# A change to a kernel

A Trainium2 kernel in Tile for eight cores. Each change is traced through the code before it is run; then its result is given, and at the end why.

## The inputs

From the reference program:

~~~python
kernel_name = 'mk_seq_postln_d1_jaxref_r4_cd425a'
~~~

The reference program's inputs, by name, type and shape, before any split over the cores:

~~~text
L0_attn_x: bfloat16 [8, 512, 256]
L0_attn_ln_w: bfloat16 [2, 256]
L0_attn_ln_b: bfloat16 [2, 256]
L0_attn_in_proj_w: bfloat16 [2, 1160, 256]
L0_attn_conv_w: bfloat16 [2, 640, 4]
L0_attn_conv_b: bfloat16 [2, 640]
L0_attn_dt_bias: bfloat16 [2, 8]
L0_attn_A_log: bfloat16 [2, 8]
L0_attn_D: bfloat16 [2, 8]
L0_attn_rms_w: bfloat16 [2, 512]
L0_attn_out_proj_w: bfloat16 [2, 256, 512]
L0_ffn_gate_w: bfloat16 [256, 8]
L0_ffn_gate_b: bfloat16 [8]
L0_ffn_w1: bfloat16 [8, 256, 2048]
L0_ffn_b1: bfloat16 [8, 2048]
L0_ffn_w2: bfloat16 [8, 1024, 256]
L0_ffn_b2: bfloat16 [8, 256]
~~~

## The kernel

This version passes the check below.

~~~python
import concourse.bass as bass
from concourse import mybir
F32 = mybir.dt.float32
F16 = mybir.dt.float16
BF16 = mybir.dt.bfloat16
ALU = mybir.AluOpType
ACT = mybir.ActivationFunctionType
EPS = 1e-5
CAP = 192
def input_shard_spec():
    return {"L0_attn_x": (("core_a", "core_b", "hbm"), None, None)}
def kernel(tc, ins, outs):
    nc = tc.nc
    V, S, G, T = nc.vector, nc.scalar, nc.gpsimd, nc.tensor
    out = outs[0]
    P = 128
    x_d = ins["L0_attn_x"]
    from contextlib import ExitStack
    with ExitStack() as es:
        cst = es.enter_context(tc.sbuf_pool(name="cst", bufs=1))
        sm = es.enter_context(tc.sbuf_pool(name="sm", bufs=2))
        aes = ExitStack()
        aw = aes.enter_context(tc.sbuf_pool(name="aw", bufs=1))
        wk2 = aes.enter_context(tc.sbuf_pool(name="wk2", bufs=2))
        wk3 = aes.enter_context(tc.sbuf_pool(name="wk3", bufs=3))
        psM = aes.enter_context(tc.psum_pool(name="psM", bufs=5))
        psS = aes.enter_context(tc.psum_pool(name="psS", bufs=1))
        xb = cst.tile([P, 4, 256], BF16, name="xb")
        nc.sync.dma_start(xb[:], x_d[0].rearrange("(c p) d -> p c d", p=P))
        wn, wdt, won = [], [], []
        for l in range(2):
            wn.append(aw.tile([P, 9, 256], BF16, name=f"wn{l}"))
            wdt.append(aw.tile([8, 256], BF16, name=f"wdt{l}"))
            won.append(aw.tile([P, 2, 512], BF16, name=f"won{l}"))
        rows = aw.tile([26, P], BF16, name="rows")
        cwr = aw.tile([10, 512], BF16, name="cwr")
        dtbr = aw.tile([1, 16], BF16, name="dtbr")
        AD = aw.tile([P, 2, 16], BF16, name="AD")
        def load_w(l):
            w_d = ins["L0_attn_in_proj_w"]
            nc.sync.dma_start(wn[l][:, 4:9, :], w_d[l, 512:1152, :].rearrange("(j p) d -> p j d", p=P))
            nc.sync.dma_start(wdt[l][:], w_d[l, 1152:1160, :])
            nc.sync.dma_start(wn[l][:, 0:4, :], w_d[l, 0:512, :].rearrange("(j p) d -> p j d", p=P))
            nc.sync.dma_start(won[l][:], ins["L0_attn_out_proj_w"][l].rearrange("(j p) d -> p j d", p=P))
        nc.scalar.dma_start(rows[10:14, :], ins["L0_attn_ln_w"][:, :].rearrange("l (j p) -> (l j) p", p=P))
        nc.scalar.dma_start(rows[14:18, :], ins["L0_attn_ln_b"][:, :].rearrange("l (j p) -> (l j) p", p=P))
        nc.scalar.dma_start(rows[0:10, :], ins["L0_attn_conv_b"][:, :].rearrange("l (j p) -> (l j) p", p=P))
        nc.scalar.dma_start(rows[18:26, :], ins["L0_attn_rms_w"][:, :].rearrange("l (j p) -> (l j) p", p=P))
        nc.gpsimd.dma_start(cwr[:], ins["L0_attn_conv_w"][:, :, :].rearrange("l (j p) k -> (l j) (p k)", p=P))
        load_w(0)
        nc.gpsimd.dma_start(dtbr[:], ins["L0_attn_dt_bias"][:, :].rearrange("(o l) h -> o (l h)", o=1))
        nc.gpsimd.dma_start(AD[:, 0, :], ins["L0_attn_A_log"][:, :].flatten().partition_broadcast(P))
        nc.gpsimd.dma_start(AD[:, 1, :], ins["L0_attn_D"][:, :].flatten().partition_broadcast(P))
        load_w(1)
        gwb = cst.tile([P, 2, 8], BF16, name="gwb")
        nc.sync.dma_start(gwb[:], ins["L0_ffn_gate_w"][:, :].rearrange("(k p) e -> p k e", p=P))
        gbb = cst.tile([1, 8], BF16, name="gbb")
        nc.sync.dma_start(gbb[:], ins["L0_ffn_gate_b"][:].rearrange("(o e) -> o e", o=1))
        b1b = cst.tile([P, P], BF16, name="b1b")
        nc.sync.dma_start(b1b[:], ins["L0_ffn_b1"][:, :].rearrange("e (j p) -> (e j) p", p=P))
        b2b = cst.tile([8, 256], BF16, name="b2b")
        nc.sync.dma_start(b2b[:], ins["L0_ffn_b2"][:, :])
        w1s, w2s = [], []
        def load_expert(e, pool):
            w = pool.tile([P, 2, 2048], BF16, name=f"w1_{e}")
            nc.sync.dma_start(w[:], ins["L0_ffn_w1"][e].rearrange("(k p) f -> p k f", p=P))
            w1s.append(w)
            w = pool.tile([P, 8, 256], BF16, name=f"w2_{e}")
            nc.sync.dma_start(w[:], ins["L0_ffn_w2"][e].rearrange("(k p) f -> p k f", p=P))
            w2s.append(w)
        for e in range(6):
            load_expert(e, cst)
        nc.scalar.preload_act_table_set("natural_log_exp_and_others")
        ones = cst.tile([P, P], F16, name="ones")
        V.memset(ones[:], 1.0)
        nhalf = cst.tile([P, 4], F32, name="nhalf")
        V.memset(nhalf[:], -0.5)
        epsT = cst.tile([P, 1], F32, name="epsT")
        V.memset(epsT[:], EPS)
        def sel(nm, op, pat, base, cm, dt=F16):
            t = cst.tile([P, P], dt, name=nm)
            G.affine_select(out=t[:], in_=ones[:], pattern=pat, compare_op=op, fill=0.0, base=base, channel_multiplier=cm)
            return t
        identb = sel("identb", ALU.is_equal, [[-1, P]], 0, 1, BF16)
        ident = sel("ident", ALU.is_equal, [[-1, P]], 0, 1)
        tri_inc = sel("tri_inc", ALU.is_ge, [[1, P]], 0, -1)
        tri_gt = sel("tri_gt", ALU.is_gt, [[-1, P]], 0, 1)
        tri_lt = sel("tri_lt", ALU.is_gt, [[1, P]], 0, -1)
        iotai = cst.tile([P, CAP], mybir.dt.int32, name="iotai")
        G.iota(iotai[:], pattern=[[1, CAP]], base=1, channel_multiplier=0)
        iota = cst.tile([P, CAP], F16, name="iota")
        G.tensor_copy(iota[:], iotai[:])
        gw = cst.tile([P, 2, 8], F16, name="gw")
        G.tensor_copy(gw[:], gwb[:])
        b1 = cst.tile([P, 8, 16], F32, name="b1")
        b2 = cst.tile([8, 256], F16, name="b2")
        G.tensor_copy(b2[:], b2b[:])
        vec = aw.tile([P, 26], F32, name="vec")
        cwf = aw.tile([P, 4, 10], F32, name="cwf")
        Aneg = aw.tile([P, 16], F32, name="Aneg")
        Dp = aw.tile([P, 2, 4], F32, name="Dp")
        BTs = []
        for i in range(2):
            t = aw.tile([P, 256], F16, name=f"BT{i}")
            V.memset(t[64:128, :], 0.0)
            BTs.append(t)
        pres = []
        for l in range(2):
            t = aw.tile([P, 5, 516], F16, name=f"pre{l}")
            V.memset(t[:, :, 0:4], 0.0)
            pres.append(t)
        WT = [aw.tile([P, 2, 1160], F16, name=f"WT{l}") for l in range(2)]
        WoT = [aw.tile([P, 4, 256], F16, name=f"WoT{l}") for l in range(2)]
        dconv = [aw.tile([P, 5, 4, P], F16, name=f"dconv{l}") for l in range(2)]
        dD = [aw.tile([P, 4, P], F16, name=f"dD{l}") for l in range(2)]
        def prep_vec():
            ps = psM.tile([P, 26], BF16, name="mm", tag="mm")
            T.transpose(ps[:], rows[:], identb[0:26, 0:26])
            V.tensor_copy(vec[:], ps[:])
        def prep_cw():
            ps = psM.tile([P, 4, 10], BF16, name="mm", tag="mm")
            for k in range(4):
                T.transpose(ps[:, k, :], cwr[:].rearrange("r (p k) -> r k p", k=4)[:, k, :], identb[0:10, 0:10])
            V.tensor_copy(cwf[:], ps[:])
        def prep_b1():
            ps = psM.tile([P, P], BF16, name="mm", tag="mm")
            T.transpose(ps[:], b1b[:], identb[:])
            V.tensor_copy(b1[:].rearrange("p e j -> p (e j)"), ps[:])
        def prep_AD():
            S.activation(Aneg[:], AD[:, 0, :], ACT.Exp)
            G.tensor_scalar(Aneg[:], Aneg[:], -1.0, None, ALU.mult)
            for l in range(2):
                for hh in range(2):
                    G.tensor_copy(Dp[64 * hh:64 * hh + 64, l, :], AD[64 * hh:64 * hh + 64, 1, :].rearrange("p (l q two) -> p l q two", l=2, two=2)[:, l, :, hh])
        def prep_xbc(l):
            for k in range(2):
                ps = psM.tile([P, 5, P], BF16, name="mm", tag="mm")
                for j in range(5):
                    T.transpose(ps[:, j, :], wn[l][:, 4 + j, k * P:(k + 1) * P], identb[:])
                S.copy(WT[l][:, k, 512:1152], ps[:].rearrange("p a b -> p (a b)"))
            ps = psM.tile([P, 2, 8], BF16, name="mm", tag="mm")
            for k in range(2):
                T.transpose(ps[:, k, :], wdt[l][:, k * P:(k + 1) * P], identb[0:8, 0:8])
            S.copy(WT[l][:, :, 1152:1160], ps[:])
        def prep_z(l):
            for k in range(2):
                ps = psM.tile([P, 4, P], BF16, name="mm", tag="mm")
                for j in range(4):
                    T.transpose(ps[:, j, :], wn[l][:, j, k * P:(k + 1) * P], identb[:])
                S.copy(WT[l][:, k, 0:512], ps[:].rearrange("p a b -> p (a b)"))
        def prep_o(l):
            ps = psM.tile([P, 4, 256], BF16, name="mm", tag="mm")
            for j in range(4):
                for m in range(2):
                    T.transpose(ps[:, j, m * P:(m + 1) * P], won[l][:, m, j * P:(j + 1) * P], identb[:])
            for j in range(4):
                V.tensor_scalar(WoT[l][:, j, :], ps[:, j, :], vec[:, 18 + 4 * l + j:19 + 4 * l + j], None, ALU.mult)
        def prep_dconv(l, eng):
            for j in (4, 0, 1, 2, 3):
                for k in range(4):
                    eng.tensor_scalar(dconv[l][:, j, k, :], ident[:], cwf[:, k, 5 * l + j:5 * l + j + 1], None, ALU.mult)
        def prep_dD(l, eng):
            for j in range(4):
                eng.tensor_scalar(dD[l][:, j, :], ident[:], Dp[:, l, j:j + 1], None, ALU.mult)
        hn = [cst.tile([P, 4, 256], F32, name=f"hn{l}") for l in range(2)]
        hx = cst.tile([P, 4, 256], F32, name="hx")
        hs = [xb, hn[0]]
        res = [xb, hx]
        x1h = cst.tile([P, 4, 256], F16, name="x1h")
        x1T = cst.tile([P, 2, 512], F16, name="x1T")
        Ps0 = cst.tile([P, 4, 2 * CAP], F16, name="Ps0")
        gmv = cst.tile([P, 4, 2], F32, name="gmv")
        grs = cst.tile([P, 4], F32, name="grs")
        lg = cst.tile([P, 4, 8], F32, name="lg")
        m8 = cst.tile([P, 4, 8], F32, name="m8")
        mk = cst.tile([P, 4, 8], F16, name="mk")
        posm = cst.tile([P, 4, 8], F32, name="posm")
        st = {}
        def ln2(src, c0, dst, tag):
            bs = sm.tile([P, 2, 6], F32, name="bs" + tag)
            mv = sm.tile([P, 2, 2], F32, name="mv" + tag)
            rs = sm.tile([P, 2], F32, name="rs" + tag)
            for c in range(2):
                V.bn_stats(bs[:, c, :], src[:, c0 + c, :])
                V.bn_aggr(mv[:, c, :], bs[:, c, :])
            S.activation(rs[:], mv[:, :, 1], ACT.Ln, bias=epsT[:])
            S.activation(rs[:], rs[:], ACT.Exp, scale=-0.5)
            for c in range(2):
                V.tensor_scalar(dst(c), src[:, c0 + c, :], mv[:, c, 0:1], rs[:, c:c + 1], ALU.subtract, ALU.mult)
        def A_steps(l, g):
            D = st[(l, g)] = {}
            c0 = 2 * g
            def a0():
                u = D["u"] = wk2.tile([P, 2, 256], F16, name="u")
                ln2(hs[l], c0, lambda c: u[:, c, :], "a")
            def a1():
                uT = D["uT"] = wk2.tile([P, 2, 256], F16, name="uT")
                ps = psM.tile([P, 2, 2, P], F16, name="mm", tag="mm")
                for k in range(2):
                    for c in range(2):
                        T.transpose(ps[:, k, c, :], D["u"][:, c, k * P:(k + 1) * P], ident[:])
                for k in range(2):
                    V.tensor_scalar(uT[:, k, :], ps[:, k].rearrange("p c t -> p (c t)"), vec[:, 10 + 2 * l + k:11 + 2 * l + k], vec[:, 14 + 2 * l + k:15 + 2 * l + k], ALU.mult, ALU.add)
            def a2():
                ps = psS.tile([P, 2, 8], F32, name="sm", tag="sm")
                for c in range(2):
                    T.matmul(ps[:, c, :], ones[0:1, :], dtbr[:, 8 * l:8 * l + 8], start=(c == 0), stop=False, skip_group_check=True)
                    for k in range(2):
                        T.matmul(ps[:, c, :], D["uT"][:, k, c * P:(c + 1) * P], WT[l][:, k, 1152:1160], start=False, stop=(k == 1), skip_group_check=True)
                ab = sm.tile([P, 2, 8], F32, name="ab")
                S.activation(ab[:], ps[:], ACT.Abs)
                S.activation(ab[:], ab[:], ACT.Exp, scale=-1.0)
                S.activation(ab[:], ab[:], ACT.Ln, bias=1.0)
                dt = D["dt"] = wk2.tile([P, 2, 8], F32, name="dt")
                V.scalar_tensor_tensor(dt[:], ps[:], 0.0, ab[:], ALU.max, ALU.add)
                dA = sm.tile([P, 2, 8], F32, name="dA")
                V.tensor_tensor(dA[:], dt[:], Aneg[:, 8 * l:8 * l + 8].unsqueeze(1).broadcast_to([P, 2, 8]), ALU.mult)
                dAh = D["dAh"] = wk2.tile([P, 2, 8], F16, name="dAh")
                V.tensor_scalar(dAh[:], dA[:], -30000.0, None, ALU.max)
                Wt = D["Wt"] = [wk3.tile([P, 8, P], F16, name="Wt") for _ in range(2)]
                for c in range(2):
                    for eng, o in ((V, slice(0, 4)), (G, slice(4, 8))):
                        eng.tensor_tensor(Wt[c][:, o], tri_inc[:].unsqueeze(1).broadcast_to([P, 4, P]),
                                          dAh[:, c, o].unsqueeze(2).broadcast_to([P, 4, P]), ALU.mult)
            def a3(js):
                def f():
                    ps = psM.tile([P, 2, 256], F32, name="mm", tag="mm")
                    n = len(js)
                    for i, j in enumerate(js):
                        for k in range(2):
                            T.matmul(ps[:, i, :], WT[l][:, k, 512 + j * P:512 + (j + 1) * P], D["uT"][:, k, :], start=(i == 0 and k == 0), stop=(k == 1), skip_group_check=True)
                    (S.copy if js[0] == 0 else V.tensor_copy)(pres[l][:, js[0]:js[0] + n, 4 + 256 * g:260 + 256 * g], ps[:, 0:n, :])
                return f
            def a4():
                ps = psS.tile([P, 2, 8], F32, name="sm", tag="sm")
                T.matmul(ps[:].rearrange("p c h -> p (c h)"), tri_gt[:], D["dAh"][:].rearrange("p c h -> p (c h)"), start=True, stop=True)
                de = D["de"] = wk2.tile([P, 2, 8], F16, name="de")
                S.activation(de[:], ps[:], ACT.Exp)
                D["L"] = [wk3.tile([P, 8, P], F16, name="L") for _ in range(2)]
                D["E"] = wk2.tile([P, 2, 4, P], F16, name="E")
                D["El"] = wk2.tile([P, 2, 4, 1], F32, name="El")
            def a5(c, q):
                def f():
                    ps = psM.tile([P, 4, P], F32, name="mm", tag="mm")
                    T.matmul(ps[:], tri_gt[:], D["Wt"][c][:, 4 * q:4 * q + 4, :], start=True, stop=True)
                    S.activation(D["L"][c][:, 4 * q:4 * q + 4, :], ps[:], ACT.Exp)
                return f
            def a5e(c):
                def f():
                    ps = psM.tile([P, 4, P], F32, name="mm", tag="mm")
                    for hh in range(2):
                        T.matmul(ps[64 * hh:64 * hh + 64], ones[:, 0:64], D["Wt"][c][:].rearrange("p (q two) t -> p q two t", two=2)[:, :, hh, :], start=True, stop=True, skip_group_check=True)
                    S.activation(D["E"][:, c], ps[:], ACT.Exp)
                    S.activation(D["El"][:, c], ps[:, :, P - 1:P], ACT.Exp)
                return f
            def a6(js):
                def f():
                    if js[0] == 4:
                        D["xT"] = wk2.tile([P, 4, 256], F16, name="xT")
                        D["CC"] = wk2.tile([P, 256], F16, name="CC")
                        D["BT"] = BTs[g]
                    ps = psM.tile([P, 2, 256], F32, name="mm", tag="mm")
                    for i, j in enumerate(js):
                        for k in range(4):
                            T.matmul(ps[:, i, :], dconv[l][:, j, k, :], pres[l][:, j, 256 * g + 1 + k:256 * g + 257 + k], start=(i == 0 and k == 0), stop=(k == 3), skip_group_check=True)
                    for i, j in enumerate(js):
                        cb = vec[:, 5 * l + j:5 * l + j + 1]
                        if j < 4:
                            S.activation(D["xT"][:, j, :], ps[:, i, :], ACT.Silu, bias=cb)
                        else:
                            S.activation(D["BT"][0:64, :], ps[0:64, i, :], ACT.Silu, bias=cb[0:64])
                            S.activation(D["CC"][64:128, :], ps[64:128, i, :], ACT.Silu, bias=cb[64:128])
                            V.tensor_copy(D["CC"][0:64, :], D["CC"][64:128, :])
                return f
            def a7(jp):
                def f():
                    if jp == 0:
                        D["zs"] = wk2.tile([P, 4, 256], F16, name="zs")
                    ps = psM.tile([P, 2, 256], F32, name="mm", tag="mm")
                    for i in range(2):
                        j = 2 * jp + i
                        for k in range(2):
                            T.matmul(ps[:, i, :], WT[l][:, k, j * P:(j + 1) * P], D["uT"][:, k, :], start=(i == 0 and k == 0), stop=(k == 1), skip_group_check=True)
                    S.activation(D["zs"][:, 2 * jp:2 * jp + 2, :], ps[:], ACT.Silu)
                return f
            H = dict(ln=a0, uT=a1, dt=a2, p4=a3((4,)), p01=a3((0, 1)), p23=a3((2, 3)), de=a4)
            C = dict(L=[a5(0, 0), a5(0, 1), a5(1, 0), a5(1, 1)], E=[a5e(0), a5e(1)], bc=a6((4,)), x=[a6((0, 1)), a6((2, 3))], z=[a7(0), a7(1)])
            return H, C
        def B_steps(l, g, cc):
            D = st[(l, g)]
            c = 2 * g + cc
            cs = slice(cc * P, cc * P + P)
            R = {}
            def b0():
                px = psS.tile([P, 5, P], F16, name="px", tag="px")
                for j in range(4):
                    T.transpose(px[:, j, :], D["xT"][:, j, cs], ident[:])
                if c < 3:
                    T.transpose(px[:, 4, :], D["BT"][:, cs], ident[:])
                xdt = R["xdt"] = wk2.tile([P, 8, 64], F16, name="xdt")
                V.tensor_tensor(xdt[:], px[:, 0:4, :].rearrange("p a (b q) -> p (a b) q", q=64),
                                D["dt"][:, cc, :].unsqueeze(2).broadcast_to([P, 8, 64]), ALU.mult)
                if c < 3:
                    Bt = R["Bt"] = wk2.tile([P, 64], F16, name="Bt")
                    S.copy(Bt[:], px[:, 4, 0:64])
                    xdd = R["xdd"] = wk2.tile([P, 8, 64], F16, name="xdd")
                    G.tensor_tensor(xdd[:], xdt[:], D["de"][:, cc, :].unsqueeze(2).broadcast_to([P, 8, 64]), ALU.mult)
            def b1():
                pg = psM.tile([P, P], F32, name="mm", tag="mm")
                T.matmul(pg[:], D["BT"][:, cs], D["CC"][:, cs], start=True, stop=True)
                Gm = wk2.tile([P, P], F16, name="Gm")
                V.tensor_tensor(Gm[:], pg[:], tri_inc[:], ALU.mult)
                M = R["M"] = wk2.tile([P, 8, P], F16, name="M")
                V.tensor_tensor(M[:], D["L"][cc][:], Gm[:].unsqueeze(1).broadcast_to([P, 8, P]), ALU.mult)
                if c > 0:
                    Cd = R["Cd"] = wk2.tile([P, 4, P], F16, name="Cd")
                    G.tensor_tensor(Cd[:], D["E"][:, cc], D["CC"][:, cs].unsqueeze(1).broadcast_to([P, 4, P]), ALU.mult)
            def b2():
                py = R["py"] = psS.tile([P, 4, P], F32, name="py", tag="py")
                for q in range(4):
                    T.matmul(py[:, q, :], dD[l][:, q, :], D["xT"][:, q, cs], start=(q == 0), stop=False, skip_group_check=True)
                if c > 0:
                    S0 = st[(l, "S")]
                    for h in range(8):
                        o = slice((h % 2) * 64, (h % 2) * 64 + 64)
                        T.matmul(py[o, h // 2, :], S0[o, h // 2, :], R["Cd"][o, h // 2, :], start=False, stop=False, skip_group_check=True)
            def b3():
                py = R["py"]
                for h in range(8):
                    o = (h % 2) * 64
                    T.matmul(py[o:o + 64, h // 2, :], R["xdt"][:, h, :], R["M"][:, h, :], start=False, stop=True, skip_group_check=True)
                if cc == 0:
                    D["yz"] = wk2.tile([P, 4, 256], F16, name="yz")
                V.tensor_tensor(D["yz"][:, :, cs], py[:], D["zs"][:, :, cs], ALU.mult)
                if c < 3:
                    pS = psM.tile([P, 4, 64], F32, name="mm", tag="mm")
                    for hh in range(2):
                        T.matmul(pS[64 * hh:64 * hh + 64], R["Bt"][:], R["xdd"][:].rearrange("p (q two) x -> p q two x", two=2)[:, :, hh, :], start=True, stop=True, skip_group_check=True)
                    Sn = wk2.tile([P, 4, 64], F16, name="Sn")
                    if c == 0:
                        V.tensor_copy(Sn[:], pS[:])
                    else:
                        tmp = wk2.tile([P, 4, 64], F32, name="tmp")
                        V.tensor_tensor(tmp[:], st[(l, "S")][:], D["El"][:, cc].broadcast_to([P, 4, 64]), ALU.mult)
                        V.tensor_tensor(Sn[:], pS[:], tmp[:], ALU.add)
                    st[(l, "S")] = Sn
            def b4():
                yzc = D["yz"][:, :, cs]
                sq = wk2.tile([P, 4, P], F16, name="sq")
                S.activation(sq[:], yzc, ACT.Square, scale=1.0 / 16.0)
                pq = psS.tile([P, 1], F32, name="sm", tag="sm")
                for j in range(4):
                    T.matmul(pq[:], sq[:, j, :], ones[:, 0:1], start=(j == 0), stop=(j == 3))
                rr = sm.tile([P, 1], F32, name="rr")
                V.tensor_scalar(rr[:], pq[:], 256.0 / 512.0, EPS, ALU.mult, ALU.add)
                G.tensor_tensor(rr[:], rr[:], nhalf[:, 0:1], ALU.pow)
                po = psM.tile([P, 256], F32, name="mm", tag="mm")
                for j in range(4):
                    T.matmul(po[:], D["yz"][:, j, cs], WoT[l][:, j, :], start=(j == 0), stop=(j == 3))
                V.scalar_tensor_tensor(hn[l][:, c, :], po[:], rr[:], res[l][:, c, :], ALU.mult, ALU.add)
                if l == 0:
                    G.tensor_tensor(hx[:, c, :], hn[0][:, c, :], xb[:, c, :], ALU.add)
            return [b0, b1, b2, b3, b4]
        def G_steps(c):
            ya = hn[1][:, c, :]
            def g0():
                bs = sm.tile([P, 6], F32, name="gbs")
                V.bn_stats(bs[:], ya)
                V.bn_aggr(gmv[:, c, :], bs[:])
                S.activation(grs[:, c:c + 1], gmv[:, c, 1:2], ACT.Ln, bias=epsT[:])
                S.activation(grs[:, c:c + 1], grs[:, c:c + 1], ACT.Exp, scale=-0.5)
                V.tensor_scalar(x1h[:, c, :], ya, gmv[:, c, 0:1], grs[:, c:c + 1], ALU.subtract, ALU.mult)
            def g1():
                ps = psM.tile([P, 2, P], F16, name="mm", tag="mm")
                for k in range(2):
                    T.transpose(ps[:, k, :], x1h[:, c, k * P:(k + 1) * P], ident[:])
                V.tensor_copy(x1T[:, :, c * P:(c + 1) * P], ps[:])
                pg = psM.tile([P, 8], F32, name="mm", tag="mm")
                T.matmul(pg[:], ones[0:1, :], gbb[:], start=True, stop=False)
                for k in range(2):
                    T.matmul(pg[:], x1T[:, k, c * P:(c + 1) * P], gw[:, k, :], start=False, stop=(k == 1))
                V.max(m8[:, c, :], pg[:])
                V.tensor_scalar(mk[:, c, :], pg[:], m8[:, c, 1:2], None, ALU.is_ge)
                V.tensor_copy(lg[:, c, :], pg[:])
                pp = psM.tile([P, 8], F32, name="mm", tag="mm")
                for i in range(c):
                    T.matmul(pp[:], ones[:], mk[:, i, :], start=(i == 0), stop=False)
                T.matmul(pp[:], tri_lt[:], mk[:, c, :], start=(c == 0), stop=True)
                V.scalar_tensor_tensor(posm[:, c, :], pp[:], 1.0, mk[:, c, :], ALU.add, ALU.mult)
                for i in range(2):
                    V.tensor_scalar(Ps0[:, c, i * CAP:(i + 1) * CAP], iota[:], posm[:, c, i:i + 1], None, ALU.is_equal)
            return [g0, g1]
        def merge(a, b):
            i = 0
            for n, f in enumerate(a):
                f()
                while i < len(b) and (i + 1) * len(a) <= (n + 1) * len(b):
                    b[i]()
                    i += 1
            for f in b[i:]:
                f()
        def exp_set():
            nc.scalar.preload_act_table_set("natural_log_exp_and_others")
        def silu_set():
            nc.scalar.preload_act_table_set("silu_and_others")
        def run(*fs):
            for f in fs:
                f()
        order = tc.manual_schedule(engines={mybir.EngineType.Activation, mybir.EngineType.Pool})
        with order:
            (H0, C0), (H1, C1) = A_steps(0, 0), A_steps(0, 1)
            H0["ln"]()
            prep_vec()
            prep_cw()
            H1["ln"]()
            H0["uT"]()
            prep_AD()
            prep_xbc(0)
            run(H0["dt"], H0["p4"], H0["p01"], H0["p23"], H0["de"])
            prep_dconv(0, V)
            prep_dD(0, V)
            run(H1["uT"], *C0["L"][:2], H1["dt"])
            run(*C0["L"][2:], H1["de"], *C0["E"], H1["p4"], H1["p01"], H1["p23"])
            prep_z(0)
            run(silu_set, C0["bc"], *C0["x"], *C0["z"], exp_set)
            prep_o(0)
            B0, B1 = B_steps(0, 0, 0), B_steps(0, 0, 1)
            run(*C1["L"][:2], B0[0], *C1["L"][2:], B0[1], B1[0], *C1["E"], silu_set, B0[2], B0[3], B1[1], C1["bc"], B0[4], B1[2], B1[3], *C1["x"], B1[4], *C1["z"], exp_set)
            (H2, C2), (H3, C3) = A_steps(1, 0), A_steps(1, 1)
            B0, B1 = B_steps(0, 1, 0), B_steps(0, 1, 1)
            run(H2["ln"])
            prep_xbc(1)
            run(B0[0], H2["uT"], B0[1], H2["dt"], B1[0], B0[2], H2["p4"], B0[3], H2["p01"], H2["p23"], H2["de"], B1[1], B0[4], B1[2], B1[3], B1[4])
            prep_dconv(1, V)
            prep_dD(1, V)
            run(C2["L"][0], C2["L"][1], H3["ln"], C2["L"][2], C2["L"][3], H3["uT"], H3["dt"], *C2["E"], H3["de"], H3["p4"], H3["p01"], H3["p23"])
            prep_z(1)
            run(silu_set, C2["bc"], *C2["x"], *C2["z"], exp_set)
            prep_o(1)
            prep_b1()
            B0, B1 = B_steps(1, 0, 0), B_steps(1, 0, 1)
            run(*C3["L"][:2], B0[0], *C3["L"][2:], B0[1], B1[0], *C3["E"], silu_set, B0[2], B0[3], B1[1], C3["bc"], B0[4], B1[2], B1[3], *C3["x"], B1[4], *C3["z"])
            B0, B1 = B_steps(1, 1, 0), B_steps(1, 1, 1)
            Gs = [G_steps(c) for c in range(4)]
            run(exp_set, B0[0], B1[0], B0[1], B1[1], B0[2], B0[3], Gs[0][0], B1[2], B0[4], Gs[0][1], B1[3], Gs[1][0], B1[4], Gs[2][0], Gs[1][1], Gs[3][0], silu_set, Gs[2][1], Gs[3][1])
        aes.close()
        wk = es.enter_context(tc.sbuf_pool(name="moe", bufs=1))
        wk2 = es.enter_context(tc.sbuf_pool(name="moe2", bufs=2))
        wk3 = es.enter_context(tc.sbuf_pool(name="moe3", bufs=4))
        psH = es.enter_context(tc.psum_pool(name="psH", bufs=4))
        psG = es.enter_context(tc.psum_pool(name="psG", bufs=2))
        psO = es.enter_context(tc.psum_pool(name="psO", bufs=1))
        for e in (6, 7):
            load_expert(e, wk)
        Ps = [Ps0] + [wk.tile([P, 4, 2 * CAP], F16, name=f"Ps{p}") for p in range(1, 4)]
        Pw = [wk.tile([P, 4, 2 * CAP], F16, name=f"Pw{p}") for p in range(4)]
        x1 = wk.tile([P, 4, 256], F32, name="x1")
        def slots(p):
            for c in range(4):
                for i in range(2):
                    e = 2 * p + i
                    V.tensor_scalar(Ps[p][:, c, i * CAP:(i + 1) * CAP], iota[:], posm[:, c, e:e + 1], None, ALU.is_equal)
        def wslots(p):
            for c in range(4):
                for i in range(2):
                    e = 2 * p + i
                    G.tensor_scalar(Pw[p][:, c, i * CAP:(i + 1) * CAP], iota[:], posm[:, c, e:e + 1], Wg[:, c, e:e + 1], ALU.is_equal, ALU.mult)
        acc = psO.tile([P, 4, 256], F32, name="acc")
        xgs, pts, ats, yws = {}, {}, {}, {}
        def gather(p):
            xg = wk2.tile([P, 2, 2 * CAP], F16, name="xg")
            for k in range(2):
                ps = psG.tile([P, 2 * CAP], F32, name="gt", tag="gt")
                for c in range(4):
                    T.matmul(ps[:], x1h[:, c, k * P:(k + 1) * P], Ps[p][:, c, :], start=(c == 0), stop=(c == 3))
                (V.tensor_copy if k == 0 else S.copy)(xg[:, k, :], ps[:])
            xgs[p] = xg
        def ptrans(p):
            pt = wk2.tile([P, 3, 4, P], F16, name="pt")
            for hf in range(2):
                ps = psG.tile([P, 6, P], F16, name="gt", tag="gt")
                for i in range(6):
                    b, c = divmod(hf * 6 + i, 4)
                    T.transpose(ps[:, i, :], Pw[p][:, c, b * P:(b + 1) * P], ident[:])
                (V.tensor_copy if hf == 0 else S.copy)(pt[:].rearrange("p b c t -> p (b c) t")[:, hf * 6:hf * 6 + 6, :], ps[:])
            pts[p] = pt
        def w1(p, i, fs):
            e = 2 * p + i
            if p not in ats:
                ats[p] = wk2.tile([P, 8, 2 * CAP], BF16, name="at")
            o = slice(i * CAP, (i + 1) * CAP)
            for f in fs:
                ps = psH.tile([P, 2, CAP], F32, name="h", tag="h")
                for g in range(2):
                    col = (1 - g) * 1024 + f * P
                    for k in range(2):
                        T.matmul(ps[:, g, :], w1s[e][:, k, col:col + P], xgs[p][:, k, o], start=(g == 0 and k == 0), stop=(k == 1), skip_group_check=True)
                sg = wk3.tile([P, CAP], BF16, name="sg")
                S.activation(sg[:], ps[:, 0, :], ACT.Silu, bias=b1[:, e, 8 + f:9 + f])
                V.scalar_tensor_tensor(ats[p][:, f, o], ps[:, 1, :], b1[:, e, f:f + 1], sg[:], ALU.add, ALU.mult)
        def w2(p, last=False):
            yw = wk2.tile([P, 3, 256], BF16, name="yw")
            at = ats[p]
            for b in range(3):
                ps = psH.tile([P, 256], F32, name="y", tag="h")
                if b == 1:
                    for i in range(2):
                        for f in range(8):
                            T.matmul(ps[64 * i:64 * i + 64, :], at[:, f, P + 64 * i:P + 64 * i + 64], w2s[2 * p + i][:, f, :],
                                     start=(f == 0), stop=(f == 7), skip_group_check=True)
                else:
                    for f in range(8):
                        T.matmul(ps[:], at[:, f, b * P:(b + 1) * P], w2s[2 * p + b // 2][:, f, :], start=(f == 0), stop=(f == 7))
                (V.tensor_copy if b == 1 else S.copy)(yw[:, b, :], ps[:])
            yws[p] = yw
        def scatter(p, c4=range(4)):
            for b, c in ([(b, c) for b in range(2) for c in range(4)] + [(2, c) for c in range(4)]):
                T.matmul(acc[:, c, :], pts[p][:, b, c, :], yws[p][:, b, :], start=False, stop=(p == 3 and b == 2), skip_group_check=True)
        with tc.manual_schedule(engines={mybir.EngineType.PE, mybir.EngineType.Activation, mybir.EngineType.Pool}):
            gather(0)
            mid = sm.tile([P, 4, 1], F32, name="mid")
            V.tensor_tensor(mid[:], m8[:, :, 0:1], m8[:, :, 1:2], ALU.add)
            ex = sm.tile([P, 4, 8], F32, name="ex")
            V.scalar_tensor_tensor(ex[:], mid[:].broadcast_to([P, 4, 8]), -0.5, lg[:], ALU.mult, ALU.add)
            S.activation(ex[:], ex[:], ACT.Tanh)
            V.tensor_scalar(ex[:], ex[:], 0.5, 0.5, ALU.mult, ALU.add)
            Wg = sm.tile([P, 4, 8], F32, name="Wg")
            V.tensor_tensor(Wg[:], ex[:], mk[:], ALU.mult)
            Wgh = sm.tile([P, 4, 8], F16, name="Wgh")
            V.tensor_copy(Wgh[:], Wg[:])
            pp = psG.tile([P, 8], F32, name="pp", tag="gt")
            for c in range(4):
                T.matmul(pp[:], ones[:], mk[:, c, :], start=(c == 0), stop=(c == 3))
            mxf = sm.tile([P, 1], F32, name="mxf")
            V.tensor_reduce(mxf[:], pp[:], mybir.AxisListType.X, ALU.max)
            mxi = sm.tile([P, 1], mybir.dt.int32, name="mxi")
            V.tensor_copy(mxi[:], mxf[:])
            over = nc.values_load(mxi[0:1, 0:1], min_val=0, max_val=512)
            wslots(0)
            slots(1)
            pwt = psG.tile([8, 4, P], F16, name="pwt", tag="gt")
            w1(0, 0, range(0, 2))
            for c in range(4):
                T.transpose(pwt[:, c, :], Wgh[:, c, :], ident[:])
            WgT = sm.tile([8, 4, P], F16, name="WgT")
            S.copy(WgT[:], pwt[:])
            w1(0, 0, range(2, 4))
            for c in range(4):
                T.matmul(acc[:, c, :], WgT[:, c, :], b2[:], start=(c % 2 == 0), stop=False, skip_group_check=True)
            for p in range(4):
                w1(p, 0, range(4, 8))
                if p == 0:
                    ptrans(0)
                w1(p, 1, range(8))
                if p < 3:
                    gather(p + 1)
                    if p < 2:
                        slots(p + 2)
                    wslots(p + 1)
                    ptrans(p + 1)
                else:
                    for c in range(4):
                        G.tensor_scalar(x1[:, c, :], hn[1][:, c, :], gmv[:, c, 0:1], grs[:, c:c + 1], ALU.subtract, ALU.mult)
                w2(p)
                if p < 3:
                    w1(p + 1, 0, range(0, 4))
                if p == 3:
                    nc.scalar.preload_act_table_set("natural_log_exp_and_others")
                scatter(p)
            with tc.If(over > CAP):
                Wov = wk.tile([P, 4, 8], F32, name="Wov")
                V.tensor_scalar(Wov[:], posm[:], float(CAP), None, ALU.is_gt)
                V.tensor_tensor(Wov[:], Wov[:], Wg[:], ALU.mult)
                for e in range(8):
                    for c in range(4):
                        at = wk.tile([P, 8, P], BF16, name="ato")
                        for f in range(8):
                            ps = psH.tile([P, 2, P], F32, name="h", tag="h")
                            for g in range(2):
                                col = (1 - g) * 1024 + f * P
                                for k in range(2):
                                    T.matmul(ps[:, g, :], w1s[e][:, k, col:col + P], x1T[:, k, c * P:(c + 1) * P], start=(g == 0 and k == 0), stop=(k == 1), skip_group_check=True)
                            sg = wk3.tile([P, P], BF16, name="sg")
                            S.activation(sg[:], ps[:, 0, :], ACT.Silu, bias=b1[:, e, 8 + f:9 + f])
                            V.scalar_tensor_tensor(at[:, f, :], ps[:, 1, :], b1[:, e, f:f + 1], sg[:], ALU.add, ALU.mult)
                        ps = psH.tile([P, 256], F32, name="y", tag="h")
                        for f in range(8):
                            T.matmul(ps[:], at[:, f, :], w2s[e][:, f, :], start=(f == 0), stop=(f == 7))
                        V.scalar_tensor_tensor(x1[:, c, :], ps[:], Wov[:, c, e:e + 1], x1[:, c, :], ALU.mult, ALU.add)
                nc.scalar.preload_act_table_set("natural_log_exp_and_others")
        y2 = wk.tile([P, 4, 256], F32, name="y2")
        obs = [wk.tile([P, 2, 256], BF16, name=f"ob{g}") for g in range(2)]
        every = [wk.tile([P, 8, 512], BF16, name=f"every{g}") for g in range(2)]
        for g in range(2):
            mv = sm.tile([P, 2, 2], F32, name="omv")
            rs = sm.tile([P, 2], F32, name="ors")
            for i in range(2):
                c = 2 * g + i
                V.tensor_tensor(y2[:, c, :], acc[:, c, :], x1[:, c, :], ALU.add)
                bs = sm.tile([P, 6], F32, name="obs")
                V.bn_stats(bs[:], y2[:, c, :])
                V.bn_aggr(mv[:, i, :], bs[:])
            S.activation(rs[:], mv[:, :, 1], ACT.Ln, bias=epsT[:])
            S.activation(rs[:], rs[:], ACT.Exp, scale=-0.5)
            for i in range(2):
                V.tensor_scalar(obs[g][:, i, :], y2[:, 2 * g + i, :], mv[:, i, 0:1], rs[:, i:i + 1], ALU.subtract, ALU.mult)
        with tc.collective(replica_groups=[list(range(8))], shared_outs=[every[0][:], every[1][:]], sems=2) as cc:
            for g in range(2):
                cc.remote_dma_broadcast_einops(every[g][:], obs[g][:].rearrange("p c d -> p (c d)"), remote_sem=cc.sems[g], repeat="R p f -> S p R f")
            for g in range(2):
                cc.wait_inc(cc.sems[g], 16, acquire=[every[g][:]])
        o_d = out[:, :, :].rearrange("r (c p) d -> p r c d", p=P)
        for g in range(2):
            for i in range(2):
                (nc.sync if i == 0 else nc.scalar).dma_start(out=o_d[:, :, 2 * g + i, :], in_=every[g][:, :, i * 256:(i + 1) * 256])
~~~

## The check

Each version is built for the chip and then run in the instruction-level simulator with its race detector on. The run must end, and the outputs must be finite and agree with the reference within bounds. A version can fail by a data race, a semaphore race, a deadlock, NaN or inf, wrong values, a read of memory that it has not written, or a refusal by the build. The simulator fills memory that was never written with NaN and refuses most reads of bytes that still belong to an earlier tile. Tile gives a tile its slot at its first write; tiles of one tag take their slots in the order in which the code first writes them, while other ready work may be reordered; a deadlock over slots is found when the kernel is built. The race detector takes semaphore waits and drains, with what follows from them, as order. Queue order serves between TensorE's matmuls and transposes, except in the row-tile case below; on another engine it does not order a compute instruction's write after an earlier compute instruction's read, whatever the distance. It also counts as data races, when nothing orders them, two engines on one PSUM bank and 32-partition quadrant, reads included; two matmuls from different row tiles of one tiling mode into one bank and quadrant; and two Pool instructions in which different Q7 cores both read or both write the same 16 partitions, the cores being counted from each operand's start partition. A wait on an engine's compute instruction covers its earlier compute instructions. Most reads of SBUF or PSUM bytes last written under another tensor's name are refused, padding included.

## Change 1, to the kernel above

~~~diff
--- before.py
+++ after.py
@@ -1,5 +1,6 @@
 import concourse.bass as bass
 from concourse import mybir
+from concourse import replica_groups as rg
 F32 = mybir.dt.float32
 F16 = mybir.dt.float16
 BF16 = mybir.dt.bfloat16
@@ -535,7 +536,6 @@
             V.tensor_reduce(mxf[:], pp[:], mybir.AxisListType.X, ALU.max)
             mxi = sm.tile([P, 1], mybir.dt.int32, name="mxi")
             V.tensor_copy(mxi[:], mxf[:])
-            over = nc.values_load(mxi[0:1, 0:1], min_val=0, max_val=512)
             wslots(0)
             slots(1)
             pwt = psG.tile([8, 4, P], F16, name="pwt", tag="gt")
@@ -550,14 +550,14 @@
             for p in range(4):
                 w1(p, 0, range(4, 8))
                 if p == 0:
-                    ptrans(0)
+                    over = nc.values_load(mxi[0:1, 0:1], min_val=0, max_val=512)
                 w1(p, 1, range(8))
+                ptrans(p)
                 if p < 3:
                     gather(p + 1)
                     if p < 2:
                         slots(p + 2)
                     wslots(p + 1)
-                    ptrans(p + 1)
                 else:
                     for c in range(4):
                         G.tensor_scalar(x1[:, c, :], hn[1][:, c, :], gmv[:, c, 0:1], grs[:, c:c + 1], ALU.subtract, ALU.mult)
@@ -605,10 +605,17 @@
             for i in range(2):
                 V.tensor_scalar(obs[g][:, i, :], y2[:, 2 * g + i, :], mv[:, i, 0:1], rs[:, i:i + 1], ALU.subtract, ALU.mult)
         with tc.collective(replica_groups=[list(range(8))], shared_outs=[every[0][:], every[1][:]], sems=2) as cc:
-            for g in range(2):
-                cc.remote_dma_broadcast_einops(every[g][:], obs[g][:].rearrange("p c d -> p (c d)"), remote_sem=cc.sems[g], repeat="R p f -> S p R f")
-            for g in range(2):
-                cc.wait_inc(cc.sems[g], 16, acquire=[every[g][:]])
+            for arm in tc.SwitchCoreId([mybir.EngineType.Pool], n=128):
+                rank = arm.logical % 8
+                base = arm.logical - rank
+                root = rg.PhysicalAddress.from_phys(rg.logical_to_physical_core_id(base))
+                for g in range(2):
+                    cc.remote_dma(every[g][:, rank, :], obs[g][:].rearrange("p c d -> p (c d)"), remote_sem=cc.sems[g],
+                                  pid=root.pnc, routing_id=root.rid, dma_engine_mask=rg.get_dma_mask_from_physical(arm.pa.phys, root.phys))
+                if rank == 0:
+                    total = sum(rg.get_dma_mask_from_physical(rg.logical_to_physical_core_id(base + r), root.phys).bit_count() for r in range(8))
+                    for g in range(2):
+                        cc.wait_inc(cc.sems[g], total, acquire=[every[g][:]])
         o_d = out[:, :, :].rearrange("r (c p) d -> p r c d", p=P)
         for g in range(2):
             for i in range(2):
~~~

### Trace

1. The diff, hunk by hunk.
 - The import adds `replica_groups as rg`.
 - `over = nc.values_load(mxi[0:1, 0:1], ...)` leaves its place after the copy into `mxi`, and reappears inside the `p` loop at `p == 0`. It touches `mxi` in pool `sm` and the registers read by `tc.If(over > CAP)`.
 - `ptrans(0)` after `w1(0, 0, range(4, 8))` and `ptrans(p + 1)` after `wslots(p + 1)` go. A single `ptrans(p)` follows `w1(p, 1, range(8))`. This touches tag `gt` of `psG` (two slots), `pt` in `wk2` (two slots) and `Pw[p]`.
 - The collective changes from `remote_dma_broadcast_einops` on both `g`, followed by waits for 16, to a Pool switch over 128 core ids. Each arm sends `obs[g]` to `every[g][:, rank, :]` of one root, and only the `rank == 0` arm waits. This touches `every`, `obs` and `cc.sems[0..1]`.
 - The four output DMAs are context lines and do not change.

2. `values_load`. Does anything need `over` before its new place? The only use is `tc.If(over > CAP)`, after the whole loop, and `p == 0` runs on the first trip, so the name is bound. Could `mxi` lose its slot? It is the one tile of its name in `sm`, written once by `V.tensor_copy(mxi[:], mxf[:])`. Its bytes are written under its own name before the load. Closed.

3. `ptrans` at `p = 0`. The first writes of tag `gt` now run: gather(0) k=0, gather(0) k=1, `pp`, `pwt`, ptrans(0) hf=0, ptrans(0) hf=1, gather(1) k=0, gather(1) k=1. With two slots, hf=0 takes the slot of `pp`, whose last read is `V.tensor_reduce`. hf=1 takes that of `pwt`, read by `S.copy(WgT[:], pwt[:])`, which precedes it on the Activation queue. Neither release depends on a later PE instruction.
 Size: `[P, 6, P]` F16 is 6*128*2 = 1536 bytes, within a 2 KiB bank.

4. Middle trip, `p = 1`: w1(1,0) on `f` 4 to 7, w1(1,1), ptrans(1), gather(2), slots(3), wslots(2), w2(1), w1(2,0) on 0 to 3, scatter(1). Who writes `Pw[1]`? `wslots(1)` on Pool, during trip 0. Who writes `Ps[2]` for gather(2)? `slots(2)` on Vector, also in trip 0.
 Could the fixed orders deadlock? ptrans(1) on PE waits for Pool's wslots(1), and `Pw` has a tile per `p`, so Pool waits for no PE read. The evacuations are one on Vector and one on Scalar, in the same order as the transposes. No cycle appears.

5. Last trip, `p = 3`: ptrans(3) reads `Pw[3]`, written by wslots(3) in trip 2. `scatter(3)` reads `pts[3]`, set in this trip. For `pt`, the third allocation (p=2) reuses the slot of p=0, whose reads are in scatter(0), at the end of trip 0 and thus earlier on PE. The `p = 3` tile reuses that of `p = 1`, read by scatter(1). Each `pts[p]` is defined before `scatter(p)`. The reordering holds on all four trips.

6. The send side of the collective. For core id 5, `rank = 5`, `base = 0`, and `root` is the physical address of core 0. The source is `obs[g]` flattened to `[128, 512]` BF16, and the destination `every[g][:, 5, :]` is also `[128, 512]`. For ranks 0 to 7 the destination slices are disjoint, so two senders never write the same bytes. `obs` is fully written by both `i` trips before the send.

7. The count. Does `total` match the increments? The old wait of 16 for eight senders means two increments per sender, in line with sixteen engines shared over eight destinations. The new wait sums `bit_count()` of the same mask function that the senders pass, for r = 0 to 7 against the same root. If each engine in the mask posts one increment, root receives exactly `total` on each of its two semaphores. The Trainium skill's DMA page says that each participating engine posts its +1 after its own data, so a full count means landed data, provided that a remote DMA keeps to that rule. The counts agree on these lines, though the helpers' bodies are not printed.

8. The receive side of root. `acquire=[every[g][:]]` is inside the Pool arm, and the later DMAs on sync and scalar read `every[g]`. The acquire is the access that lets Tile order those reads after Pool's wait. On core 0 all eight rows, r = 0 to 7, have landed by then. Its store is sound.

9. The receive side of cores 1 to 7. Who writes `every` there? Every arm's destination is `pid=root.pnc, routing_id=root.rid`, so core 3 writes its row into core 0's SBUF, and no core writes into core 3's. The old broadcast, `repeat="R p f -> S p R f"`, filled every core's tile. No memset and no local copy of `every` exists in the file. On core 3 rows 0 to 7 of `every[0]` and `every[1]` therefore receive no byte at all.

10. Does something keep these cores from reading the tile? The read is `dma_start(out=o_d[:, :, 2 * g + i, :], in_=every[g][:, :, i * 256:(i + 1) * 256])`, for g = 0, 1 and i = 0, 1. It stands after the `with tc.collective` block, outside the switch and outside `if rank == 0`. All eight cores execute it. On core 3 each of the four DMAs reads 8*256 BF16 per partition, which is all 8 KiB per tile over the two `i`.

11. What lies in those bytes? `every` is in pool `moe`, opened after `aes.close()` has released `aw`, `wk2` and `wk3`. Where it reuses that space, the bytes were last written under names such as `WT0` or `dconv0`, and such a read is refused. Where the space was never used, it holds NaN. Both are cases of the same unwritten read; the exact addresses are not printed.

12. Could the run examine only core 0's `out`? The printed lines do not say. That would excuse a NaN in another core's output, but not a refused read on that core if all eight are simulated under the stated memory rule.

13. Weighing. The transposes, the `over` load and the semaphore count close. The one certain departure on every schedule is that cores 1 to 7 store a tile that nothing has filled. The forecast is a refused read of unwritten or foreign bytes at the first output DMA of a non-root core, with NaN in its output as the next likeliest form. A pass remains possible only if those cores' stores are not examined.

Verdict before the run: it reads memory that it has not written, or goes out of bounds (chance of passing: 27 in 100).

### Result

The version read memory that it had not written, or went out of bounds.

~~~text
concourse.bass_interp.WorkerFailure: Worker process crashed during simulation: 7 (exit code 1)
Worker 7 raised RuntimeError: Attempt to read data for sbuf tensor every0_4903 (id: 617) accessed memory that's potentially conflicting with
- E_850 (line 241, id: 155)
- El_851 (line 242, id: 156)
- E_1011 (line 241, 
~~~

## Trying a fix

Steps 9 to 11 found it: worker 7 reads `every0_4903` (id 617), which no sender filled, over bytes of `E` and `El` (`wk2`, lines 241 and 242; the list is cut). All eight cores store `every`, so the sends must reach each one.

~~~diff
--- before.py
+++ after.py
@@ -609,12 +609,12 @@
                 rank = arm.logical % 8
                 base = arm.logical - rank
-                root = rg.PhysicalAddress.from_phys(rg.logical_to_physical_core_id(base))
+                peers = [rg.PhysicalAddress.from_phys(rg.logical_to_physical_core_id(base + r)) for r in range(8)]
                 for g in range(2):
-                    cc.remote_dma(every[g][:, rank, :], obs[g][:].rearrange("p c d -> p (c d)"), remote_sem=cc.sems[g],
-                                  pid=root.pnc, routing_id=root.rid, dma_engine_mask=rg.get_dma_mask_from_physical(arm.pa.phys, root.phys))
-                if rank == 0:
-                    total = sum(rg.get_dma_mask_from_physical(rg.logical_to_physical_core_id(base + r), root.phys).bit_count() for r in range(8))
-                    for g in range(2):
-                        cc.wait_inc(cc.sems[g], total, acquire=[every[g][:]])
+                    for peer in peers:
+                        cc.remote_dma(every[g][:, rank, :], obs[g][:].rearrange("p c d -> p (c d)"), remote_sem=cc.sems[g],
+                                      pid=peer.pnc, routing_id=peer.rid, dma_engine_mask=rg.get_dma_mask_from_physical(arm.pa.phys, peer.phys))
+                total = sum(rg.get_dma_mask_from_physical(peer.phys, arm.pa.phys).bit_count() for peer in peers)
+                for g in range(2):
+                    cc.wait_inc(cc.sems[g], total, acquire=[every[g][:]])
         o_d = out[:, :, :].rearrange("r (c p) d -> p r c d", p=P)
         for g in range(2):
~~~

Each core now receives eight disjoint rows per `g`, and its wait sums the same masks that its senders pass, so the four stores read landed data. No SBUF is added. The risks are the sixteen sends in each of 128 arms, and masks between non-root pairs, which the first run may not have exercised in the count. A join that pads to the largest total could also expose unequal mask sizes. A pass is more likely than not. Chance of passing: 70 in 100.

The patched version passed the check.

The run confirms that filling `every` on all eight cores ends the refused read, and it accepts the summed counts; the patched version was not run on a chip. The patch cures the fault but gives up the gather to one root. Storing from the root alone would also remove the read, but would leave `out` unwritten on the other cores. No run tested the moved `ptrans` or `over` load alone.

## Why change 1 failed

The check refuses most reads of bytes last written under another tensor's name. `wait_inc` executes nothing by default; reads after the join wait for the largest announced count, to which the join pads the other arms, so nothing hangs and nothing is filled. Before the change, the broadcast filled every core's tile; after it, every arm sends to the rank 0 core only. On a chip the seven cores would store stale bytes into `out` (not run).

The trace in hindsight. The forecast was right. Steps 9 to 11 decided it. Step 8 is false in "lets Tile order those reads after Pool's wait": by default `wait_inc` executes nothing on Pool, and later accesses of the acquired buffers wait for the count themselves. Step 7 rested on unprinted helper bodies; the patched version takes its counts from the same mask function, for every pair of cores in the group, and the simulator accepts them. Step 11 offered `WT0` or `dconv0` as examples; the tensors that the printed part of the message names come from `wk2`, which it did list. Step 12's doubt is settled in part: the refusal ended worker 7, but whether the outputs of cores 1 to 7 are compared is still not shown. Step 7's old count, 2 × 8 = 16, holds.

To carry over. When a broadcast is replaced by sends to one root, check that every later read of the received tile sits under the same rank condition, or send to every core that reads it, or fill the tile there by other means; an acquire or padded count lets a core proceed but writes no bytes on cores that received none.
